# A change to a kernel

A Trainium2 kernel in raw Bass. Each change is traced through the code before it is run; then its result is given, and at the end why.

## The inputs

From the reference program:

~~~python
kernel_name = 'mk_adaln_d2_jaxref_r8_0e26ff'
~~~

The reference program's inputs, by name, type and shape:

~~~text
L0_attn_x: float32 [4, 1024, 128]
L0_attn_W_in: float32 [128, 512]
L0_attn_b_in: float32 [512]
L0_attn_conv_w: float32 [256, 1, 4]
L0_attn_conv_b: float32 [256]
L0_attn_A: float32 [256, 16]
L0_attn_C: float32 [256, 16]
L0_attn_Dp: float32 [256]
L0_attn_W_out: float32 [256, 128]
L0_attn_b_out: float32 [128]
L0_ffn_w_ln1: float32 [128]
L0_ffn_Wq: float32 [128, 1024]
L0_ffn_Wkva: float32 [128, 48]
L0_ffn_Wkvb: float32 [16, 512]
L0_ffn_Wo: float32 [1024, 128]
L0_ffn_w_ln2: float32 [128]
L0_ffn_Wgate: float32 [128, 8]
L0_ffn_expert_bias: float32 [8]
L0_ffn_Wg: float32 [8, 128, 64]
L0_ffn_Wu: float32 [8, 128, 64]
L0_ffn_Wd: float32 [8, 64, 128]
L0_ffn_sWg: float32 [1, 128, 64]
L0_ffn_sWu: float32 [1, 128, 64]
L0_ffn_sWd: float32 [1, 64, 128]
L0_c: float32 [4, 128]
L0_wmod: float32 [128, 768]
L1_attn_Wd_q_w: float32 [128, 64]
L1_attn_Wd_q_b: float32 [64]
L1_attn_Wu_q_w: float32 [64, 128]
L1_attn_Wu_q_b: float32 [128]
L1_attn_Wq_r_w: float32 [64, 128]
L1_attn_Wq_r_b: float32 [128]
L1_attn_Wk_r_w: float32 [128, 128]
L1_attn_Wk_r_b: float32 [128]
L1_attn_Wd_kv_w: float32 [128, 64]
L1_attn_Wd_kv_b: float32 [64]
L1_attn_Wu_k_w: float32 [64, 128]
L1_attn_Wu_k_b: float32 [128]
L1_attn_Wu_v_w: float32 [64, 128]
L1_attn_Wu_v_b: float32 [128]
L1_attn_Wo_w: float32 [128, 128]
L1_attn_Wo_b: float32 [128]
L1_ffn_Wr: float32 [128, 8]
L1_ffn_W1: float32 [8, 128, 512]
L1_ffn_b1: float32 [8, 512]
L1_ffn_W2: float32 [8, 512, 128]
L1_ffn_b2: float32 [8, 128]
L1_ffn_fw1: float32 [128, 512]
L1_ffn_fb1: float32 [512]
L1_ffn_fw2: float32 [512, 128]
L1_ffn_fb2: float32 [128]
L1_c: float32 [4, 128]
L1_wmod: float32 [128, 768]
~~~

## The kernel

This version passes the check below. Parts that the changes do not touch are left out, as marked.

~~~python
import numpy as np
from contextlib import ExitStack, contextmanager
import concourse.bass as bass
from concourse import mybir
F32 = mybir.dt.float32
BF16 = mybir.dt.bfloat16
ALU = mybir.AluOpType
ACT = mybir.ActivationFunctionType
AX = mybir.AxisListType
B, T, D = 4, 1024, 128
N = B * T
E = 256
NS = 16
H = 16
HG = 4
NG = H // HG
# ... lines 17 to 153 left out
def mean_rows(pe, S, ps, sq, b):
    for k in range(4):
        for c in range(2):
            h, q = 4 * (b // 2) + k, 2 * (b % 2) + c
            at = b * T + c * CH + k * 128
            last = pe.matmul(ps[32 * q:32 * q + 32, 0:128], S.mean_sel[:, h, :], sq[:, at:at + 128], start=(h == 0), stop=(h == 2 * B - 1))
    return last
def spread_rows(pe, S, ps, rows, pair):
    for k in range(4):
        for q in range(4):
            h, at = 4 * pair + k, pair * 2 * T + q * CH + k * 128
            last = pe.matmul(ps[:, at:at + 128], S.spread[32 * q:32 * q + 32, h, :], rows[32 * q:32 * q + 32, :], start=True, stop=True)
# ... lines 166 to 215 left out
def rmsnorm(nc, S, src, dst, weight, name):
    with stage(nc) as ctx:
# ... lines 218 to 220 left out
        squared, meansq, root, inverted, spread = [semaphore(nc, ctx, f"{name}_{x}") for x in
# ... lines 222 to 468 left out
    for to, x in ((W.WqnT, "Wq_nT"), (W.Wo, "Wo0")):
# ... lines 470 to 472 left out
    for to, x in ((W.Wk, "WkA"), (W.Wl, "Wkv_l"), (W.cos, "cosP"), (W.sin, "sinP"), (W.one_row, "one_row"), (W.mask, "mask_wide"),
                  (W.sums, "sums_of0")):
        sp.dma_start(to[:, :], A[x]).then_inc(W.loaded, 16)
    sp.dma_start(W.Wq[:, :, 32:64], A["Wq_r"].rearrange("d (h r) -> d h r", r=32)).then_inc(W.loaded, 16)
def latent_attention(nc, S, A):
    with stage(nc) as ctx:
        xn = ctx.enter_context(nc.sbuf_tensor("xn0", [D, N], F32))
        rmsnorm(nc, S, S.hT, xn, "ln1", "rms1")
        latent_scores(nc, S, A, xn)
def latent_scores(nc, S, A, xn):
    R, M, KT, NGR = 16, 17, T // 128, B * NG
    NQ, NOB, NB, PR, NFIRST = 3, 4, 3, 4, 6
    STEPS = [(c, kt, max(c * CH, kt * 128), (c + 1) * CH - max(c * CH, kt * 128)) for c in range(2) for kt in range(4 * c + 4)]
    NI = len(STEPS)
    FIRST = sum(s[0] == 0 for s in STEPS)
    DIAGONAL = [i for i, (c, kt, q0, _) in enumerate(STEPS) if q0 == kt * 128]
    ND = len(DIAGONAL)
    NORM_AT = FIRST
    def turn_steps(n):
        return {3 if n == 0 else 2: 2 * n + 1, NI - 3: 2 * n + 2} if n + 1 < NGR else {2: 2 * n + 1}
    def key_units(b):
        return [("k", b, c) for c in range(2)] + [("v", b)]
    def query_units(n):
        return [("q", n, p, c) for c in range(2) for p in range(2)]
    def max_units(n, halves=range(2)):
        return [("max", n, qt, p, lo, min(CH, (qt + 1) * 128 - lo)) for c in halves for qt in range(c * KT // 2, (c + 1) * KT // 2)
                for p in range(2) for lo in range(0, (qt + 1) * 128, CH)]
    def phase_units(n):
        out = max_units(n + 1) if n + 1 < NGR else []
        extra = (key_units((n + 2) // NG) if n + 2 < NGR and (n + 2) % NG == 0 else []) + (query_units(n + 2) if n + 2 < NGR else [])
        for k, unit in enumerate(extra):
            out.insert(min(len(out), 1 + 2 * k), unit)
        if n % NG == 1 and n >= NG:
            for c in range(2):
                out.insert(len(out) - 3 + 2 * c, ("out", n // NG - 1, c))
        return out
    def cost(unit):
        return {"max": unit[-1], "v": CH, "out": 2 * CH}.get(unit[0], CH) + 64
    units = [("q", 0, p, 0) for p in range(2)] + max_units(0, (0,))
    units.insert(0, ("k", 0, 0))
    for k, unit in enumerate([("k", 0, 1), ("q", 0, 0, 1), ("q", 0, 1, 1), ("v", 0)]):
        units.insert(5 + 2 * k, unit)
    FIRST_HALF = len(units)
    TURN_FROM, SCORES_FROM = FIRST_HALF + 2, FIRST_HALF + 5
    first_parts = {2: (0, 1, 2), 9: (3,), 11: (4,), 13: (5,)}
    units += max_units(0, (1,))
    for k, unit in enumerate(query_units(1)):
        units.insert(SCORES_FROM + 1 + 4 * k, unit)
    phase_from = []
    for n in range(NGR):
        phase_from.append(len(units))
        units += phase_units(n)
    phase_from.append(len(units))
    tile_of, reduced_by, turn_of = [], {}, {}
    tiles = 0
    for unit in units:
        tile_of.append(tiles)
        tiles += 2 if unit[0] == "max" else 1
        if unit[0] in ("q", "k"):
            turn_of[unit] = len(turn_of)
        if unit[0] == "max":
            reduced_by[2 * unit[1] + unit[2] // (KT // 2)] = tiles
    v_tile = {unit[1]: t for unit, t in zip(units, tile_of) if unit[0] == "v"}
    out_tile = {unit[1]: t for unit, t in zip(units, tile_of) if unit[0] == "out"}
    emitted_by = {}
    edges = [(0, 0, 2, SCORES_FROM, phase_from[0])]
    edges += [(n, 3 if n == 0 else 1, NI if n + 1 < NGR else NI - 1, phase_from[n], phase_from[n + 1]) for n in range(NGR)]
    for n, first, last, lo, hi in edges:
        span = [n * NI + k for k in range(first, last + 1)]
        weight = [STEPS[k % NI][3] + 256 for k in span]
        total, at, share = sum(cost(u) for u in units[lo:hi]), lo, 0
        for k, w in zip(span, weight):
            share += w / sum(weight)
            while at < hi and sum(cost(u) for u in units[lo:at]) < share * total - 1:
                at += 1
            emitted_by[k] = at
    def emitted(n, i):
        return emitted_by.get(n * NI + i, SCORES_FROM)
    order = [("turn", 0)]
    for n in range(NGR):
        for i in range(NI):
            if i in turn_steps(n):
# ... lines 555 to 561 stand in the diff
            return ctx.enter_context(nc.sbuf_tensor("l_" + name, shape, dt))
        def sem(name):
            return semaphore(nc, ctx, "l_" + name)
        W = S.latent
        Wq, Wk, Wl, Wvo, cos, sin, one_row, mask = W.Wq, W.Wk, W.Wl, W.Wvo, W.cos, W.sin, W.one_row, W.mask
        Q = [sb(f"Q{i}", [128, 2, 2, CH]) for i in range(NQ)]
        Qh = [sb(f"Qh{i}", [128, 2, T], BF16) for i in range(2)]
        Ql = [sb(f"Ql{i}", [128, 2, T], BF16) for i in range(2)]
        K = [sb(f"K{i}", [128, T]) for i in range(2)]
        Kh = [sb(f"Kh{i}", [128, T], BF16) for i in range(2)]
        Kl = [sb(f"Kl{i}", [128, T], BF16) for i in range(2)]
        V = [sb(f"V{i}", [128, KT, M]) for i in range(B)]
        P = [sb(f"P{i}", [128, 2, CH]) for i in range(PR)]
        t1 = [sb(f"t1_{i}", [128, CH]) for i in range(2)]
        t2 = [sb(f"t2_{i}", [128, CH]) for i in range(2)]
        o = [sb(f"o{i}", [128, T]) for i in range(NOB)]
        packed = [sb(f"packed{i}", [128, T]) for i in range(3)]
        inv = [sb(f"inv{i}", [128, T]) for i in range(2)]
        flat = [sb(f"flat{i}", [128, HG * T // 128]) for i in range(2)]
        masked = [sb(f"masked{i}", [128, CH], BF16) for i in range(NB)]
        m_half, m_neg = sb("m_half", [128, 2, 2, 2, KT]), [sb(f"m_neg{c}", [128, 2, 2, KT // 2]) for c in range(2)]
        m_row = [sb(f"m_row{c}", [2 * KT, 128]) for c in range(2)]
        ps_st = [ctx.enter_context(nc.psum_tensor(f"l_ps_st{i}", [128, 2, CH], F32)) for i in range(2)]
        ps_t = ctx.enter_context(nc.psum_tensor("l_ps_t", [128, NB, CH], F32))
        ps_o = ctx.enter_context(nc.psum_tensor("l_ps_o", [128, CH], F32))
        absorbed, absorb_kept = sem("absorbed"), sem("absorb_kept")
        cleared, ones_set = sem("cleared"), sem("ones_set")
        tile_ready, tile_freed, summed = sem("tile_ready"), sem("tile_freed"), sem("summed")
        rotated, halved, split = sem("rotated"), sem("halved"), sem("split")
        split_first = sem("split_first")
        st_ready, consumed, selected, pv_done = sem("st_ready"), sem("consumed"), sem("selected"), sem("pv_done")
        m_ready, m_landed = sem("m_ready"), [sem("m_landed0"), sem("m_landed1")]
        m_turned = sem("m_turned")
        o_kept, sums_stored, flat_loaded, inverted = sem("o_kept"), sem("sums_stored"), sem("flat_loaded"), sem("inverted")
        inv_stored, inv_loaded, normed = sem("inv_stored"), sem("inv_loaded"), sem("normed")
        o_packed = sem("o_packed")
        spread_last, normed_last, out_made = sem("spread_last"), sem("normed_last"), sem("out_made")
        block = ctx.enter_context(nc.Block())
        def place(u):
            x, cols = units[u][1], slice(units[u][-1] * CH, (units[u][-1] + 1) * CH)
            if units[u][0] == "k":
                return K[x % 2][:, cols], Kh[x % 2][:, cols], Kl[x % 2][:, cols]
            p = units[u][2]
            return Q[x % NQ][:, units[u][-1], p, :], Qh[x % 2][:, p, cols], Ql[x % 2][:, p, cols]
        @block.sync
        def _(sp):
            def place_maxima(h):
                n, c = h // 2, h % 2
                sp.wait_ge(consumed, slot["turn", h] + 1)
                for a in range(2):
                    sp.dma_start(Q[n % NQ][64 * a:64 * a + 1, c, :, :].rearrange("x p (k c) -> x (p k) c", c=128),
# ... lines 613 to 623 stand in the diff
                sp.wait_ge(inv_stored, 16 * (n + 1))
                if n >= 4:
                    sp.wait_ge(normed, 2 * (n // 2 - 1))
# ... lines 627 to 639 stand in the diff
                    fetch_sums(n - 1)
                place_maxima(2 * n + 1)
                if n:
                    spread_sums(n - 1)
                if n + 1 < NGR:
                    place_maxima(2 * n + 2)
        @block.tensor
        def _(pe):
            def tile(k):
                return ps_t[:, k % NB, :]
            def emit(u):
                unit, t = units[u], tile_of[u]
                kind, x = unit[0], unit[1]
                held = t + (2 if kind == "max" else 1) - NB
                if held > 0:
                    pe.wait_ge(tile_freed, held)
                if kind == "max":
                    _, n, qt, p, lo, w = unit
                    r = turn_of["q", n, p, qt // 4]
                    if r < NFIRST:
                        pe.wait_ge(split_first, r + 1)
                    else:
                        pe.wait_ge(split, r - NFIRST + 1)
                    for x, (q, k) in enumerate(((Qh, Kh), (Qh, Kl), (Ql, Kh))):
                        for a in range(2):
                            rows = slice(64 * a, 64 * a + 64)
                            last = pe.matmul(tile(t + a)[:, 0:w], q[n % 2][rows, p, qt * 128:(qt + 1) * 128], k[n // NG % 2][rows, lo:lo + w],
                                             start=(x == 0), stop=(x == 2))
                    last.then_inc(tile_ready, 2)
                elif kind == "v":
                    for kt in range(KT):
                        last = pe.matmul(tile(t)[:, kt * R:(kt + 1) * R], xn[:, x * T + kt * 128:x * T + (kt + 1) * 128], Wl[:, :],
                                         start=True, stop=True)
                    last.then_inc(tile_ready, 1)
                elif kind == "out":
                    c = unit[2]
                    pe.wait_ge(normed, 4 * (x + 1))
                    for g in range(2):
                        last = pe.matmul(tile(t), Wvo[:, g, :], packed[(2 * x + g) % 3][:, c * CH:(c + 1) * CH],
                                         start=(g == 0), stop=(g == 1))
                    last.then_inc(tile_ready, 1)
                elif kind == "k":
                    pe.matmul(tile(t), Wk[:, :], xn[:, batch(x, unit[2])], start=True, stop=True)\
                      .then_inc(tile_ready, 1)
                else:
                    _, n, p, c = unit
                    h = (n % NG) * HG + 2 * p
                    pe.matmul(tile(t), Wq[:, h:h + 2, :].rearrange("d h r -> d (h r)"),
                              xn[:, batch(n // NG, c)], start=True, stop=True).then_inc(tile_ready, 1)
            def turn(h):
                x = slot["turn", h]
                if x >= 2:
                    pe.wait_ge(consumed, x - 1)
                pe.wait_ge(m_ready, h + 1)
                pe.transpose(ps_st[x % 2][0:2 * KT, 0, 0:128], m_neg[h % 2][:, :, :, :].rearrange("q a p k -> q (a p k)"), S.ident[:, :])\
                  .then_inc(m_turned, 1)
            def scores(n, i, p):
                c, kt, q0, w = STEPS[i]
                x = slot["s", n, i, p]
                if x >= 2:
                    pe.wait_ge(consumed, x - 1)
                if kt == 0 and p == 0:
                    pe.wait_ge(summed, turn_of["q", n, 1, c] + 1)
                    pe.wait_ge(m_landed[c], 32 * (n + 1))
                for a in range(2):
                    rows = slice(64 * a, 64 * a + 64)
                    last = pe.matmul(ps_st[x % 2][:, a, 0:w], K[n // NG % 2][rows, kt * 128:(kt + 1) * 128],
                                     Q[n % NQ][rows, c, p, q0 - c * CH:q0 - c * CH + w], start=True, stop=True)
                last.then_inc(st_ready, 1)
            def values(n, i):
                c, kt, q0, w = STEPS[i]
                pe.wait_ge(consumed, slot["s", n, i, 1] + 1)
                if i in DIAGONAL:
                    pe.wait_ge(selected, 2 * (n * ND + DIAGONAL.index(i) + 1))
                if kt == 0 and (n or i):
                    pe.wait_ge(o_kept, 2 * n + c)
                if i == 0 and n % NG == 0:
                    pe.wait_ge(tile_freed, v_tile[n // NG] + 1)
                final = i + 1 == NI or STEPS[i + 1][0] != c
                for j in range(HG):
                    last = pe.matmul(ps_o[32 * j:32 * j + M, q0 - c * CH:CH], V[n // NG][:, kt, :],
                                     P[(2 * (n * NI + i) + j // 2) % PR][:, j % 2, 0:w], start=(kt == 0), stop=final)
                last.then_inc(pv_done, 1)
            def spread_last_sums(c):
                pe.wait_ge(o_kept, 2 * (NGR - 1) + c + 1)
                if c == 0:
                    pe.wait_ge(tile_freed, tiles)
                else:
                    pe.wait_ge(normed_last, 2)
                pe.matmul(ps_t[:, 0, :], W.sums[:, :], o[(NGR - 1) % NOB][:, c * CH:(c + 1) * CH], start=True, stop=True)\
                  .then_inc(spread_last, 1)
            def out_last(c, last):
                cols = slice(c * CH, (c + 1) * CH)
                if last:
                    pe.wait_ge(normed_last, 2 * (c + 1))
                    pe.matmul(ps_t[:, 1 + c, :], Wvo[:, 2, :], o[(NGR - 1) % NOB][:, cols], start=False, stop=True).then_inc(out_made, 1)
                else:
                    pe.wait_ge(normed, 4 * B)
                    pe.matmul(ps_t[:, 1 + c, :], Wvo[:, 0, :], packed[(2 * B - 2) % 3][:, cols], start=True, stop=False)
                    pe.matmul(ps_t[:, 1 + c, :], Wvo[0:64, 1, :], packed[(2 * B - 1) % 3][0:64, cols], start=False, stop=False)
            pe.wait_ge(W.loaded, 16 * W.count)
            for g in range(NG):
                cols = slice(g * D, (g + 1) * D)
                last = pe.matmul(ps_st[0][:, 0, cols], W.WqnT[:, g, :], W.WkvbD[:, g, :], start=True, stop=True)
            for g in range(2):
                for h in range(2):
                    pe.matmul(ps_st[0][64 * h:64 * h + 64, 1, g * D:(g + 1) * D], W.WkvbP[:, 2 * g + h, :], W.Wo[:, 2 * g + h, :], start=True, stop=True)
            last = pe.matmul(ps_st[0][:, 1, 2 * D:3 * D], W.WkvbD[:, NG - 1, :], W.Wo[:, NG - 1, :], start=True, stop=True)
            last.then_inc(absorbed, 1)
            pe.wait_ge(absorb_kept, 2)
            pe.wait_ge(cleared, 2)
            pe.wait_ge(ones_set, B)
            for u in range(TURN_FROM):
                emit(u)
            turn(0)
            for u in range(TURN_FROM, SCORES_FROM):
                emit(u)
            for n in range(NGR):
                for i in range(NI):
                    if i in turn_steps(n):
                        turn(turn_steps(n)[i])
                    lo, hi = emitted(n, i - 1), emitted(n, i)
                    scores(n, i, 0)
                    for u in range(lo, min(lo + 1, hi)):
                        emit(u)
                    scores(n, i, 1)
                    for u in range(lo + 1, min(lo + 2, hi)):
                        emit(u)
                    if n + i:
                        values(n if i else n - 1, (i - 1) % NI)
                    for u in range(lo + 2, hi):
                        emit(u)
                    if n == NGR - 1 and i == FIRST + 1:
                        spread_last_sums(0)
                    if n == NGR - 1 and i == NI - 2:
                        out_last(0, False)
                        out_last(0, True)
            values(NGR - 1, NI - 1)
            spread_last_sums(1)
            out_last(1, False)
            out_last(1, True)
        @block.scalar
        def _(act):
            act.wait_ge(absorbed, 1)
            act.activation(Wq[:, :, 0:32], ps_st[0][:, 0, :].rearrange("d (h r) -> d h r", r=32), ACT.Identity).then_inc(absorb_kept, 1)
            act.activation(Wvo[:, :, :].rearrange("p g d -> p (g d)"), ps_st[0][:, 1, 0:3 * D], ACT.Identity).then_inc(absorb_kept, 1)
            def turned(h):
                act.wait_ge(m_turned, h + 1)
                if h >= 2:
                    act.wait_ge(m_landed[h % 2], 32 * (h // 2))
                act.activation(m_row[h % 2][:, :], ps_st[slot["turn", h] % 2][0:2 * KT, 0, 0:128], ACT.Identity).then_inc(consumed, 1)
# ... lines 791 to 797 stand in the diff
                if units[u][0] not in ("q", "k"):
                    return
                x, cols = units[u][1], slice(units[u][-1] * CH, (units[u][-1] + 1) * CH)
                act.wait_ge(summed, turn_of[units[u]] + 1)
                if units[u][0] == "k":
                    act.activation(Kh[x % 2][:, cols], K[x % 2][:, cols], ACT.Identity).then_inc(halved, 1)
                else:
                    act.activation(Qh[x % 2][:, units[u][2], cols], Q[x % NQ][:, units[u][-1], units[u][2], :], ACT.Identity).then_inc(halved, 1)
            for u in range(SCORES_FROM):
                halve(u)
            turned(0)
            for n in range(NGR):
                for i, (c, kt, q0, w) in enumerate(STEPS):
                    if i in turn_steps(n):
                        turned(turn_steps(n)[i])
                    for p in range(2):
                        e = 2 * (n * NI + i) + p
                        act.wait_ge(st_ready, e + 1)
                        if e >= PR:
                            act.wait_ge(pv_done, e // 2 - 1)
                        act.activation(P[e % PR][:, :, 0:w], ps_st[slot["s", n, i, p] % 2][:, :, 0:w], ACT.Exp, scale=0.125).then_inc(consumed, 1)
                    if i == 0 and n:
                        keep(n - 1, 1)
                    if i == FIRST:
                        keep(n, 0)
                    for u in range(emitted(n, i - 2), emitted(n, i - 1)):
                        halve(u)
            keep(NGR - 1, 1)
        @block.gpsimd
        def _(pool):
            for b in range(B):
                pool.memset(V[b][:, :, 0:1], 1.0).then_inc(ones_set, 1)
            def rotate(u):
                if units[u][0] not in ("q", "k"):
                    return
                x, r, cols = units[u][1], turn_of[units[u]], slice(units[u][-1] * CH, (units[u][-1] + 1) * CH)
                pool.wait_ge(tile_freed, tile_of[u] + 1)
                pool.tensor_tensor(t2[r % 2][:, :], t2[r % 2][:, :], sin[:, cols], ALU.mult).then_inc(rotated, 1)
                if units[u][0] == "q" and x >= NQ:
                    pool.wait_ge(st_ready, 2 * NI * (x - NQ + 1))
                if units[u][0] == "k" and x >= 2:
                    pool.wait_ge(st_ready, 2 * NI * NG * (x - 1))
                pool.wait_ge(rotated, r + 1)
                pool.tensor_tensor(place(u)[0], t1[r % 2][:, :], t2[r % 2][:, :], ALU.add).then_inc(summed, 1)
            def part(u):
                if units[u][0] not in ("q", "k"):
                    return
                whole, high, low = place(u)
                pool.wait_ge(halved, turn_of[units[u]] + 1)
                pool.tensor_tensor(low, whole, high, ALU.subtract).then_inc(split, 1)
# ... lines 848 to 855 stand in the diff
            for n in range(NGR):
                for i, (c, kt, q0, w) in enumerate(STEPS):
                    if i in DIAGONAL:
                        for p in range(2):
                            e = 2 * (n * NI + i) + p
                            pool.wait_ge(consumed, slot["s", n, i, p] + 1)
                            pool.affine_select(P[e % PR][:, :, 0:128], P[e % PR][:, :, 0:128], [[0, 2], [1, 128]], ALU.is_ge, 0.0,
                                               base=0, channel_multiplier=-1).then_inc(selected, 1)
                    if n % 2 == 1 and n >= 3 and i - NORM_AT in (0, 1):
                        norm((n - 3) // 2, i - NORM_AT)
                    if n == NGR - 1 and i - NORM_AT in (2, 3):
                        norm(2 * B - 1, i - NORM_AT - 2)
                    for u in range(emitted(n, i - 3), emitted(n, i - 2)):
                        part(u)
                    for u in range(emitted(n, i - 1), emitted(n, i)):
                        rotate(u)
        @block.vector
        def _(dve):
            dve.memset(m_half[:, :, :, :, :], -NEG).then_inc(cleared, 1)
            dve.memset(ps_o[:, :], 0.0).then_inc(cleared, 1)
            dve.wait_ge(cleared, 2)
            dve.wait_ge(W.loaded, 16 * W.count)
            def take(u):
                unit, t = units[u], tile_of[u]
                kind, x = unit[0], unit[1]
                ps = ps_t[:, t % NB, :]
                if kind == "max":
                    _, n, qt, p, lo, w = unit
                    for a in range(2):
                        ps = ps_t[:, (t + a) % NB, 0:w]
                        to = m_half[:, lo // CH, a, p, qt:qt + 1]
                        dve.wait_ge(tile_ready, t + a + 1)
                        if lo + w == (qt + 1) * 128:
                            dve.tensor_tensor_reduce(out=masked[(t + a) % NB][:, 0:w], in0=ps, in1=mask[:, CH - w:CH], scale=-1.0, scalar=-NEG,
                                                     op0=ALU.add, op1=ALU.min, accum_out=to).then_inc(tile_freed, 1)
                        else:
                            dve.tensor_reduce(to, ps, AX.X, ALU.max, negate=True).then_inc(tile_freed, 1)
                    return
                dve.wait_ge(tile_ready, t + 1)
                if kind == "v":
                    dve.tensor_copy(V[x][:, :, 1:M], ps[:, 0:KT * R].rearrange("q (k r) -> q k r", r=R)).then_inc(tile_freed, 1)
                elif kind == "out":
                    cols = batch(x, unit[2])
                    dve.tensor_tensor(S.hT[:, cols], S.hT[:, cols], ps, ALU.add).then_inc(tile_freed, 1)
                else:
                    c, r = unit[-1], turn_of[unit]
                    cols = slice(c * CH, (c + 1) * CH)
                    if r >= 2:
                        dve.wait_ge(summed, r - 1)
                    if kind == "k":
                        dve.scalar_tensor_tensor(out=t1[r % 2][:, :], in0=ps, scalar=one_row[:, 0:1], in1=cos[:, cols],
                                                 op0=ALU.add, op1=ALU.mult)
                    else:
                        dve.tensor_tensor(t1[r % 2][:, :], ps, cos[:, cols], ALU.mult)
                    dve.stream_shuffle(t2[r % 2][:, :], ps, [k ^ 1 for k in range(32)]).then_inc(tile_freed, 1)
            def settle(h):
                tiles = slice(h % 2 * KT // 2, (h % 2 + 1) * KT // 2)
                dve.wait_ge(tile_freed, reduced_by[h])
                if h >= 2:
                    dve.wait_ge(m_turned, h - 1)
                dve.tensor_tensor(m_neg[h % 2][:, :, :, :], m_half[:, 0, :, :, tiles], m_half[:, 1, :, :, tiles], ALU.min).then_inc(m_ready, 1)
            def invert(n):
                dve.wait_ge(flat_loaded, 16 * (n + 1))
                dve.reciprocal(flat[n % 2][:, :], flat[n % 2][:, :]).then_inc(inverted, 1)
            def part_first(r):
                u = [u for u in range(len(units)) if turn_of.get(units[u]) == r][0]
                whole, high, low = place(u)
                dve.wait_ge(halved, r + 1)
                dve.tensor_tensor(low, whole, high, ALU.subtract).then_inc(split_first, 1)
            def divide_last(c):
                n, cols = NGR - 1, slice(c * CH, (c + 1) * CH)
                dve.wait_ge(spread_last, c + 1)
                if c == 0:
                    dve.wait_ge(normed, 2 * (2 * B - 1))
                dve.reciprocal(inv[0][:, cols], ps_t[:, 0, :]).then_inc(normed_last, 1)
                dve.wait_ge(normed_last, 2 * c + 1)
                dve.tensor_tensor(o[n % NOB][:, cols], o[n % NOB][:, cols], inv[0][:, cols], ALU.mult).then_inc(normed_last, 1)
            def add_last(c):
                cols = batch(B - 1, c)
                dve.wait_ge(out_made, c + 1)
# ... lines 936 to 962 left out
    for to, x in ((W.Wd[:, 0, :], "Wd_q"), (W.Wd[:, 1, :], "Wd_kv"), (W.bd[0:64, :], "bd_q"), (W.bd[64:128, :], "bd_kv"),
                  (W.Wu[:, 0, :], "Wq_r1"), (W.Wu[:, 1, :], "Wu_q"), (W.Wk[:, :], "Wk_r1"), (W.Wkv[64:128, 0, :], "Wu_k"), (W.Wkv[64:128, 1, :], "Wu_v"), (W.bv[:, :], "bvG"),
                  (W.cos[:, :], "cos1"), (W.sin[:, :], "sin1"), (W.sums[:, :], "sums_of")):
        sp.dma_start(to, A[x]).then_inc(W.loaded, 16)
    sp.dma_start(W.Wo[:, :, :], A["WoG1"].rearrange("p (g d) -> p g d", g=2)).then_inc(W.loaded, 16)
def head_attention(nc, S, A):
    M, KT, NGR, MP = 9, T // 128, B * NG, 3
    QP, KP = (0, 0, 0, 1, 1, 2), (0, 1, 2, 0, 1, 0)
    D6 = 8 * len(QP)
    NI, NPAIR = 2 * KT, KT * HG
    HALF = NPAIR // 2
    LEAD, TURNS, INVERT_AT = 8, (6, 14), 8
    NB, PR, NBUF, NOB, NLOAD, MIX = 3, 4, 4, 4, 12, 16
# ... lines 976 to 994 left out
    sums1 = nc.dram_tensor("sums1", [NGR, 128, T], F32).ap()
    inv1 = nc.dram_tensor("inverse_sums1", [NGR, HG, T], F32).ap()
    with stage(nc) as ctx:
# ... lines 998 to 1003 left out
        G = S.heads
# ... lines 1005 to 1007 left out
        o = [sb(f"o{i}", [128, T]) for i in range(NOB)]
        packed = [sb(f"packed{i}", [128, T]) for i in range(2)]
        inv = [sb(f"inv{i}", [128, T]) for i in range(2)]
        xc, sq, rows = o[NOB - 2:], inv, [sb(f"rows{b}", [D, 128]) for b in range(2)]
        flat = [sb(f"flat{i}", [128, HG * T // 128]) for i in range(2)]
        moved = sb("moved", [D, T])
        m_half = sb("m_half", [128, 2, HG, KT])
        m_neg = [sb(f"m_neg{c}", [128, HG, KT // 2]) for c in range(2)]
        m_rest = [sb(f"m_rest{c}", [128, HG, KT // 2]) for c in range(2)]
        m_parts = [sb(f"m_parts{c}", [128, HG, MP, KT // 2], BF16) for c in range(2)]
        m_row = [sb(f"m_row{c}", [HG * MP * KT // 2, 128], BF16) for c in range(2)]
# ... lines 1019 to 1028 left out
        o_kept, sums_stored, flat_loaded, inverted = sem("o_kept"), sem("sums_stored"), sem("flat_loaded"), sem("inverted")
        inv_stored, inv_loaded, normed, joined = sem("inv_stored"), sem("inv_loaded"), sem("normed"), sem("joined")
        o_packed = sem("o_packed")
        block = ctx.enter_context(nc.Block())
        @block.sync
        def _(sp):
# ... lines 1035 to 1039 left out
            def place_maxima(n, c):
                sp.wait_ge(consumed, item["turn", 2 * n + c] + 1)
                for j in range(HG):
# ... lines 1043 to 1045 left out
            def fetch_sums(n):
                sp.wait_ge(o_kept, 2 * n + 2)
                sp.dma_start(sums1[n], o[n % NOB][:, :]).then_inc(sums_stored, 16)
                sp.wait_ge(sums_stored, 16 * (n + 1))
                if n >= 2:
                    sp.wait_ge(inv_stored, 16 * (n - 1))
                sp.dma_start(flat[n % 2][:, :], sums1[n, 8:128:32].rearrange("j (x t) -> j x t", x=32)).then_inc(flat_loaded, 16)
            def spread_sums(n):
                sp.wait_ge(inverted, n + 1)
                sp.dma_start(inv1[n].rearrange("j (x t) -> (j x) t", x=32), flat[n % 2][:, :]).then_inc(inv_stored, 16)
# ... lines 1056 to 1059 left out
                if n:
                    sp.wait_ge(o_packed, 16 * n)
                at = 32 * (n % NG)
                sp.dma_start(inv[n // NG % 2][at:at + 32, :], inv1[n].unsqueeze(1).broadcast_to([HG, 8, T])).then_inc(inv_loaded, 16)
                sp.dma_start(packed[n // NG % 2][at:at + 32, :], sums1[n].rearrange("(j r) t -> j r t", r=32)[:, 0:8, :]).then_inc(o_packed, 16)
# ... lines 1065 to 1083 left out
        def _(pe):
# ... lines 1085 to 1103 left out
            def output(key):
# ... lines 1105 to 1107 left out
                pe.matmul(to[:, 0, :], Wo[:, 0, :], packed[b % 2][:, c * CH:(c + 1) * CH], start=True, stop=True).then_inc(st_ready, 1)
# ... lines 1109 to 1121 left out
            def turn(h):
                to = free_slot(item["turn", h])
                pe.wait_ge(m_split, h + 1)
                pe.transpose(to[0:HG * MP * KT // 2, 0, 0:64].bitcast(BF16), m_parts[h % 2][:, :, :, :].rearrange("p j x k -> p (j x k)"),
                             S.ident_bf[:, :]).then_inc(m_turned, 1)
            def scores(n, i, p):
                c, kt = i // KT, i % KT
                to = free_slot(item["s", n, i, p])
                if kt == 0 and p == 0:
                    pe.wait_ge(m_landed[c], 16 * HG * (n + 1))
# ... lines 1132 to 1136 left out
            def values(n, i):
# ... lines 1138 to 1141 left out
                for j in range(HG):
                    last = pe.matmul(ps_o[32 * j:32 * j + M, :], V[b % 2][:, kt, g * HG + j, :],
# ... lines 1144 to 1156 left out
            def spread_last_sums(c):
# ... lines 1158 to 1162 left out
                pe.matmul(ps_max[:, 0, :], W.sums[:, :], o[(NGR - 1) % NOB][:, c * CH:(c + 1) * CH], start=True, stop=True)\
                  .then_inc(spread_last, 1)
            def out_last(c, last):
                cols = slice(c * CH, (c + 1) * CH)
                if last:
                    pe.wait_ge(normed_last, 2 * (c + 1))
                    pe.matmul(ps_max[:, 1 + c, :], Wo[:, 1, :], o[(NGR - 1) % NOB][:, cols], start=False, stop=True).then_inc(out_made, 1)
                else:
                    pe.wait_ge(normed, 2 * B)
                    pe.matmul(ps_max[:, 1 + c, :], Wo[0:96, 0, :], packed[(B - 1) % 2][0:96, cols], start=True, stop=False)
# ... lines 1173 to 1211 left out
        def _(act):
# ... lines 1213 to 1232 left out
            def turned(h):
                act.wait_ge(m_turned, h + 1)
                if h >= 2:
                    act.wait_ge(m_landed[h % 2], 16 * HG * (h // 2))
                act.activation(m_row[h % 2][:, :], ps_st[item["turn", h] % 2][0:HG * MP * KT // 2, 0, 0:64].bitcast(BF16), ACT.Identity)\
                   .then_inc(consumed, 1)
            def keep(n, c):
                act.wait_ge(pv_done, n * NI + (c + 1) * KT)
                if n >= NOB:
                    act.wait_ge(sums_stored, 16 * (n - NOB + 1))
                act.activation(o[n % NOB][:, c * CH:(c + 1) * CH], ps_o[:, :], ACT.Identity).then_inc(o_kept, 1)
# ... lines 1244 to 1286 left out
        def _(pool):
            def norm(b, c):
                cols, hi = slice(c * CH, (c + 1) * CH), 128 if b < B - 1 else 96
                groups = hi // 32 + NG * b
                pool.wait_ge(inv_loaded, 16 * groups)
                pool.wait_ge(o_packed, 16 * groups)
                pool.tensor_tensor(packed[b % 2][0:hi, cols], packed[b % 2][0:hi, cols], inv[b % 2][0:hi, cols], ALU.mult).then_inc(normed, 1)
# ... lines 1294 to 1334 left out
        def _(dve):
# ... lines 1336 to 1341 left out
            def invert(n):
                dve.wait_ge(flat_loaded, 16 * (n + 1))
                dve.reciprocal(flat[n % 2][:, :], flat[n % 2][:, :]).then_inc(inverted, 1)
# ... lines 1345 to 1359 left out
            def divide_last(c):
# ... lines 1361 to 1364 left out
                dve.reciprocal(inv[B % 2][:, cols], ps_max[:, 0, :]).then_inc(normed_last, 1)
                dve.wait_ge(normed_last, 2 * c + 1)
                dve.tensor_tensor(o[n % NOB][:, cols], o[n % NOB][:, cols], inv[B % 2][:, cols], ALU.mult).then_inc(normed_last, 1)
# ... lines 1368 to 1392 left out
def route(nc, S, A, src, comb):
    name = "r0_"
    with stage(nc) as ctx:
# ... lines 1396 to 1411 left out
        NLOAD = 3
        @block.sync
        def _(sp):
            sp.dma_start(Wg[:, :], A["Wgate"]).then_inc(loaded, 16)
            sp.dma_start(number[:, :], A["number"].partition_broadcast(128)).then_inc(loaded, 16)
            sp.dma_start(bias[:, :], A["gate_b"].partition_broadcast(128)).then_inc(loaded, 16)
# ... lines 1418 to 1445 left out
        def _(dve):
# ... lines 1447 to 1452 left out
            def over(x):
                return x.unsqueeze(2).broadcast_to([128, NT, X])
            def every(x):
                return x.unsqueeze(1).broadcast_to([128, NT, X])
# ... lines 1457 to 1482 left out
def head_state(nc, ctx, S):
    def sb(name, shape, dt=F32):
        return ctx.enter_context(nc.sbuf_tensor("h_" + name, shape, dt))
    G = S.heads = State()
# ... lines 1487 to 1493 left out
    G.ones_set, G.q_stored, G.k_stored = [semaphore(nc, ctx, "h_" + x) for x in ("ones_set", "q_stored", "k_stored")]
    G.loads = [semaphore(nc, ctx, f"h_loads{i}") for i in range(G.NBUF)]
    G.swapped = [semaphore(nc, ctx, f"h_swapped{i}") for i in range(2)]
    G.q1 = nc.dram_tensor("q1_parts", [B, 3, 128, T], BF16).ap()
    G.k1 = nc.dram_tensor("k1_parts", [B, 3, 128, T], BF16).ap()
def swap_rows(eng, S, u):
    G = S.heads
    for k in range(4):
        eng.dma_start(G.b[u][k:128:4, :], G.a[u][k ^ 2:128:4, :]).then_inc(G.swapped[u], 16)
def mix_turn(eng, S, b, u, done, base):
    G, W = S.heads, S.head
    a, t = G.a[u], G.b[u]
    at = base + (1 - u) * (G.MIX // 2)
# ... lines 1507 to 1509 left out
    eng.wait_ge(done, at + 2)
    eng.tensor_tensor(a[:, :], a[:, :], t[:, :], ALU.add).then_inc(done, 1)
def mix_split(eng, S, b, u, done, base):
    G = S.heads
    a, w, parts = G.a[u], G.u[u], G.parts[u]
    at = base + (1 - u) * (G.MIX // 2)
    eng.wait_ge(done, at + 3)
# ... lines 1517 to 1519 left out
    eng.wait_ge(done, at + 4)
    eng.tensor_copy(parts[:, 0, :], a[:, :]).then_inc(done, 1)
    eng.wait_ge(done, at + 5)
    eng.tensor_tensor(a[:, :], a[:, :], parts[:, 0, :], ALU.subtract).then_inc(done, 1)
    eng.wait_ge(done, at + 6)
    eng.tensor_copy(parts[:, 1, :], a[:, :]).then_inc(done, 1)
    eng.wait_ge(done, at + 7)
    eng.tensor_tensor(parts[:, 2, :], a[:, :], parts[:, 1, :], ALU.subtract).then_inc(done, 1)
def keep_parts(eng, S, b, u, done, count):
    G = S.heads
    eng.wait_ge(done, count)
    eng.dma_start((G.q1, G.k1)[u][b].rearrange("n p t -> p n t"), G.parts[u][:, :, :]).then_inc((G.q_stored, G.k_stored)[u], 16)
def load_part(eng, S, n, u):
    G = S.heads
    eng.wait_ge((G.q_stored, G.k_stored)[u], 16 * (n // NG + 1))
    src, to = (G.q1, G.k1)[u][n // NG], (G.Q, G.K)[u][n % G.NBUF]
    for a in range(2):
        lo, row = 64 * a, (n % NG) * 32 + 16 * a
        rows = src[:, row:row + 16, :].rearrange("n (r p) t -> n r (p t)", p=2)
        for count in (3, 2, 1):
            part = rows[0:count] if u else rows[3 - count].unsqueeze(0).broadcast_to([count, 8, 2 * T])
# ... lines 1541 to 1577 left out
def gated_weights(nc, ctx, S):
    NP = X // 2 + 1
# ... lines 1580 to 1585 left out
def load_gated_weights(sp, S, A):
    W, NP = S.gated, X // 2 + 1
    for to, x in ((W.Wg, "Wg"), (W.Wu, "Wu")):
        sp.dma_start(to[:, 0:NP - 1, :].rearrange("p n (a i) -> p (n a) i", a=2), A[x].rearrange("e d i -> d e i")).then_inc(W.loaded, 16)
    sp.dma_start(W.Wd[:, 0:NP - 1, :], A["Wd"].rearrange("(n a) i d -> (a i) n d", a=2)).then_inc(W.loaded, 16)
    for to, x in ((W.Wg[:, NP - 1, 0:64], "sWg"), (W.Wu[:, NP - 1, 0:64], "sWu"), (W.Wd[0:64, NP - 1, :], "sWd")):
        sp.dma_start(to, A[x][0]).then_inc(W.loaded, 16)
    sp.dma_start(W.pick[:, :, :], A["pick_e"].rearrange("e (n p) -> e n p", p=128)).then_inc(W.loaded, 16)
def gated_experts(nc, S, A, xn, comb):
    NC = N // CH
    NP = X // 2 + 1
    STEPS = NC * NP
    W, G, HW = S.gated, S.heads, S.head
    shift, scale = 0, 1
    guests = []
    for b in range(2):
        at = (2 * b + 2) * NP
        guests += [(at, "center", b), (at + 2, "rows", b), (at + 4, "spread", b)]
# ... lines 1604 to 1608 left out
    for at, x, b in guests:
        calls.setdefault(at, []).append((x, b))
# ... lines 1611 to 1811 left out
def row_scratch(nc, ctx, S):
    S.y_rows = nc.dram_tensor("y_rows", [2 * N + X * CAP, D], F32).ap()
# ... lines 1814 to 1827 left out
def load_capacity_weights(sp, S, A):
# ... lines 1829 to 1833 left out
    sp.dma_start(W.b2[:, :, :].rearrange("p e d -> p (e d)"), A["b2"].partition_broadcast(128)).then_inc(W.experts_loaded, 16)
# ... lines 1835 to 1837 left out
def capacity_experts(nc, S, A):
    F, NC, KN = 4, N // CH, 2 * NT
    SLOTS = X * CAP
    ST, NBLK, NV, NEARLY = SLOTS // 128, 8, 5, 6
# ... lines 1842 to 1848 left out
    x_rows = nc.dram_tensor("x_rows", [N, D], F32).ap()
    f_mask = nc.dram_tensor("f_mask", [1, N], BF16).ap()
    with stage(nc) as ctx:
# ... lines 1852 to 1863 left out
        G = rows[:, 0:ST * D].rearrange("p (j d) -> p j d", d=D)
# ... lines 1865 to 1878 left out
        inv, d, big, g, z, wslot = sb("inv", [128, NV, ST]), sb("d", [128, ST]), sb("big", [128, ST]), sb("g", [128, ST]), sb("z", [128, ST]), sb("wslot", [128, ST])
# ... lines 1880 to 1895 left out
        def _(sp):
# ... lines 1897 to 1902 left out
            sp.dma_start(mask[:, :], f_mask.partition_broadcast(128)).then_inc(mask_loaded, 16)
# ... lines 1904 to 2097 left out
        def _(dve):
# ... lines 2099 to 2104 left out
            def over_x(a):
                return a.unsqueeze(2).broadcast_to([128, NT, X])
            def per_t(a):
                return a.unsqueeze(1).broadcast_to([128, NT, X])
# ... lines 2109 to 2138 left out
            link(dve.tensor_tensor(slot[:, :, :], count[:, :, :], base[:, :].unsqueeze(2).broadcast_to([128, X, NT]), ALU.add))
            link(dve.tensor_tensor(over[:, :, :], elig[:, :, :], over[:, :, :], ALU.subtract))
            link(dve.tensor_tensor(over[:, :, :], over[:, :, :], notfb[:, :].unsqueeze(1).broadcast_to([128, X, NT]), ALU.mult))
# ... lines 2142 to 2159 left out
            link(dve.tensor_tensor(hot_j[:, :, :], iota_b[:, 0:ST].unsqueeze(1).broadcast_to([128, KN, ST]),
                                   j_b[:, :].unsqueeze(2).broadcast_to([128, KN, ST]), ALU.is_equal))
            for v in range(NV):
                link(dve.tensor_tensor(J[:, :, v, :], hot_j[:, :, :], V[:, v, :].unsqueeze(2).broadcast_to([128, KN, ST]), ALU.mult))
            for q in range(NBLK):
                m = slice(q * KN // NBLK, (q + 1) * KN // NBLK)
                dve.tensor_tensor(hot_p[:, m, :], iota_b[:, :].unsqueeze(1).broadcast_to([128, KN // NBLK, 128]),
                                  p_b[:, m].unsqueeze(2).broadcast_to([128, KN // NBLK, 128]), ALU.is_equal).then_inc(hot_made, 1)
            dve.wait_ge(inverted, NBLK)
            link(dve.tensor_copy(inv[:, :, :].rearrange("p v j -> p (v j)"), ps_t[0][:, 0:NV * ST]))
            link(dve.scalar_tensor_tensor(out=d[:, :], in0=inv[:, 0, :], scalar=float(NT), in1=inv[:, 1, :], op0=ALU.mult, op1=ALU.add))
# ... lines 2171 to 2175 left out
            link(dve.tensor_tensor(wslot[:, :], inv[:, 2, :], inv[:, 3, :], ALU.add))
            link(dve.tensor_tensor(wslot[:, :], wslot[:, :], inv[:, 4, :], ALU.add))
# ... lines 2178 to 2260 left out
def layout(i):
# ... lines 2262 to 2280 left out
    a = {
# ... lines 2282 to 2287 left out
        "WkvbD": np.stack([np.concatenate([beside(np.zeros((32, 32 * j + 1)), i["L0_ffn_Wkvb"][:, (g * HG + j) * 32:(g * HG + j + 1) * 32].T,
                                                  np.zeros((32, 111 - 32 * j))) for j in range(HG)]) for g in range(NG)], axis=1).reshape(128, NG * D),
        "WkvbP": np.stack([np.concatenate([beside(np.zeros((32, 16 * j)), i["L0_ffn_Wkvb"][:, (g * HG + j) * 32:(g * HG + j + 1) * 32].T,
                                                  np.zeros((32, 48 - 16 * j))) for j in range(HG)]) for g in range(NG)], axis=1).reshape(128, NG * 64),
# ... lines 2292 to 2299 left out
        "WoG1": beside(i["L1_attn_Wo_w"], beside(i["L1_attn_Wo_w"][96:].reshape(HG, 8 * D), np.zeros((HG, 24 * D))).reshape(128, D)), "Wr": i["L1_ffn_Wr"], "b2": i["L1_ffn_b2"].reshape(1, X * D), "W1": i["L1_ffn_W1"], "W2": i["L1_ffn_W2"],
# ... lines 2301 to 2335 left out
def kernel(**inputs):
# ... lines 2337 to 2340 left out
    for name, a in layout(inputs).items():
        arrays["in_" + name] = a
        A[name] = nc.dram_tensor("in_" + name, a.shape, mybir.dt.from_np(a.dtype), kind="ExternalInput").ap()
    A["out"] = nc.dram_tensor("out_xT", (D, N), F32, kind="ExternalOutput").ap()
# ... lines 2345 to 2347 left out
~~~

## The check

Each version is built for the chip and then run in the instruction-level simulator with its race detector on. The run must end, and the outputs must be finite and agree with the reference within bounds. A version can fail by a data race, a semaphore race, a deadlock, NaN or inf, wrong values, a read of memory that it has not written, or a refusal by the build. The simulator fills memory that was never written with NaN and refuses most reads of bytes that still belong to an earlier tile.

## Change 1, to the kernel above

~~~diff
--- before.py
+++ after.py
@@ -555,7 +555,7 @@
                 order.append(("turn", turn_steps(n)[i]))
             order += [("s", n, i, p) for p in range(2)]
     slot = {x: k for k, x in enumerate(order)}
-    sums0 = nc.dram_tensor("sums0", [NGR, HG, T], F32).ap()
+    sums0 = nc.dram_tensor("sums0", [NGR, 128, T], F32).ap()
     inv0 = nc.dram_tensor("inverse_sums0", [NGR, HG, T], F32).ap()
     with stage(nc) as ctx:
         def sb(name, shape, dt=F32):
@@ -613,11 +613,11 @@
                                  m_row[c][a * KT:(a + 1) * KT, :]).then_inc(m_landed[c], 16)
             def fetch_sums(n):
                 sp.wait_ge(o_kept, 2 * n + 2)
-                sp.dma_start(sums0[n], o[n % NOB][0:128:32, :]).then_inc(sums_stored, 16)
+                sp.dma_start(sums0[n], o[n % NOB][:, :]).then_inc(sums_stored, 16)
                 sp.wait_ge(sums_stored, 16 * (n + 1))
                 if n >= 2:
                     sp.wait_ge(inv_stored, 16 * (n - 1))
-                sp.dma_start(flat[n % 2][:, :], sums0[n].rearrange("j (x t) -> (j x) t", x=32)).then_inc(flat_loaded, 16)
+                sp.dma_start(flat[n % 2][:, :], sums0[n, 0:128:32].rearrange("j (x t) -> j x t", x=32)).then_inc(flat_loaded, 16)
             def spread_sums(n):
                 sp.wait_ge(inverted, n + 1)
                 sp.dma_start(inv0[n].rearrange("j (x t) -> (j x) t", x=32), flat[n % 2][:, :]).then_inc(inv_stored, 16)
@@ -627,13 +627,11 @@
                 if n >= 6:
                     sp.wait_ge(tile_ready, out_tile[(n // 2 - 3) // 2] + 1)
                 if n:
-                    sp.wait_ge(o_packed, 16 * HG * n)
-                for j in range(HG):
-                    at = 64 * (n % 2) + R * j
-                    sp.dma_start(packed[n // 2 % 3][at:at + R, :], o[n % NOB][32 * j + 1:32 * j + 1 + R, :]).then_inc(o_packed, 16)
-                for j in range(HG):
-                    at = 64 * (n % 2) + R * j
-                    sp.dma_start(inv[n // 2 % 2][at:at + R, :], inv0[n, j].partition_broadcast(R)).then_inc(inv_loaded, 16)
+                    sp.wait_ge(o_packed, 16 * n)
+                    sp.wait_ge(inv_loaded, 16 * n)
+                at = 64 * (n % 2)
+                sp.dma_start(inv[n // 2 % 2][at:at + 64, :], inv0[n].unsqueeze(1).broadcast_to([HG, R, T])).then_inc(inv_loaded, 16)
+                sp.dma_start(packed[n // 2 % 3][at:at + 64, :], sums0[n].rearrange("(j r) t -> j r t", r=32)[:, 1:1 + R, :]).then_inc(o_packed, 16)
             place_maxima(0)
             for n in range(NGR):
                 if n:
@@ -791,7 +789,6 @@
             def keep(n, c):
                 act.wait_ge(pv_done, n * NI + (NI if c else FIRST))
                 if n >= NOB:
-                    act.wait_ge(o_packed, 16 * HG * (n - NOB + 1))
                     act.wait_ge(sums_stored, 16 * (n - NOB + 1))
                 act.activation(o[n % NOB][:, c * CH:(c + 1) * CH], ps_o[:, :], ACT.Identity).then_inc(o_kept, 1)
             def halve(u):
@@ -848,8 +845,8 @@
             def norm(w, c):
                 cols, hi = slice(c * CH, (c + 1) * CH), 128 if w < 2 * B - 1 else 64
                 groups = 2 * w + hi // 64
-                pool.wait_ge(inv_loaded, 16 * HG * groups)
-                pool.wait_ge(o_packed, 16 * HG * groups)
+                pool.wait_ge(inv_loaded, 16 * groups)
+                pool.wait_ge(o_packed, 16 * groups)
                 pool.tensor_tensor(packed[w % 3][0:hi, cols], packed[w % 3][0:hi, cols], inv[w % 2][0:hi, cols], ALU.mult).then_inc(normed, 1)
             for u in range(SCORES_FROM):
                 rotate(u)
~~~

### Trace

1. Hunks in order.
- Hunk 1: DRAM `sums0` grows from [NGR, HG, T] to [NGR, 128, T]; `inv0` stays [16, 4, 1024].
- Hunk 2: `fetch_sums` stores all 128 rows of `o[n % NOB]`, and loads `flat` from rows 0, 32, 64, 96 of `sums0[n]` as a [4, 32, 32] view. Semaphores: `sums_stored`, `flat_loaded`.
- Hunk 3: `spread_sums` replaces four `packed` DMAs and four `inv` DMAs by one each. `packed` now reads `sums0[n]` instead of `o`. Waits become `o_packed` 16n plus a new `inv_loaded` 16n.
- Hunk 4: `keep` loses its `o_packed` wait and keeps `sums_stored`.
- Hunk 5: `norm` waits for 16 * groups on both semaphores.

2. Is every byte of the wider store written? The store reads `o[n % NOB][:, :]`, 128 rows by 1024. `keep(n, c)` writes `o[n % NOB][:, c * CH:(c + 1) * CH]` from `ps_o[:, :]`, all 128 partitions, for c = 0 and 1. `ps_o` rows 32j+17 to 32j+31 are never named by a matmul, since the output is `ps_o[32 * j:32 * j + M, ...]` with M = 17. They come from `dve.memset(ps_o[:, :], 0.0)`, which PE waits for with `pe.wait_ge(cleared, 2)`. The PSUM page of the Trainium skill says that clearing written-bits leaves data in place, so those rows stay 0. The store waits `o_kept` 2n + 2, which covers both halves of group n. Every stored byte is defined.

3. Do the values land in the same places? Sums sit in row 32j, since `V[b][:, :, 0:1]` is set to 1.0 and `V[x][:, :, 1:M]` holds the 16 values.
- `sums0[n, 0:128:32]` takes rows 0, 32, 64, 96. The view "j (x t) -> j x t" with x = 32 gives 4 × 32 × 32 = 4096 elements in order j, x, t. `flat` is [128, HG * T // 128] = [128, 32], also 4096; partition 32j + x receives the same elements as the old "(j x) t".
- `inv0[n]` is stored back with "(j x) t" from `flat`, unchanged, so row j holds inverse sums of head j.
- `sums0[n].rearrange("(j r) t -> j r t", r=32)[:, 1:1 + R, :]` gives rows 32j+1 to 32j+16, R = 16. The old source was `o[32 * j + 1:32 * j + 1 + R]`. The destination rows at + 16j + r match the old `at = 64 * (n % 2) + R * j`.
- `inv0[n].unsqueeze(1).broadcast_to([HG, R, T])` repeats row j 16 times into at + 16j to at + 16j + 15, as the partition broadcast did.
Layout is preserved.

4. Are the new operands legal? Each pairs a 2-D SBUF side with a 3-D DRAM side of equal element count: 128 × 32 against 4 × 32 × 32, and 64 × 1024 against 4 × 16 × 1024. The SBUF side steps partitions in dim 0 only, so the DMA page's warning about later dims stepping partitions does not apply. The zero step is on a source; the DMA page allows a source to repeat. `head_attention` builds the same forms in `sums1[n, 8:128:32].rearrange("j (x t) -> j x t", x=32)` and `inv1[n].unsqueeze(1).broadcast_to([HG, 8, T])`, so the builder accepts unequal ranks of equal order. Descriptors are far below 65,535 per engine. DRAM growth is to 16 × 128 × 4096 B = 8 MiB; SBUF does not grow.

5. Is the DRAM round trip ordered? For n = 0: at loop trip 1, `fetch_sums(0)` issues the store, then `sp.wait_ge(sums_stored, 16)`, then the flat load. `spread_sums(0)` is later in the same SP program, so its read of `sums0[0]` follows that wait. For n = 7 the wait is 128; for n = 14 (last, called at trip 15) it is 240. Each n has its own `sums0[n]`, so no DRAM slice is rewritten. `inv0[n]` is stored and SP waits `inv_stored` 16 * (n + 1) before the broadcast read. Closed by those two waits.

6. Can `o` be overwritten while a DMA still reads it? The old `o_packed` wait guarded reads of `o` by the packed copies. These now read DRAM, so the only DMA reader of `o[n % 4]` is the store. `keep(4)` waits `sums_stored` 16, so store 0 has landed. `keep(9)` waits 96, stores 0 to 5. `keep(15)` waits 192, stores 0 to 11, which covers slot 3's earlier holder 11. Stores are issued one at a time, since SP waits for each before going on, so the value 192 cannot be met by later increments. The removed wait had no remaining reader to protect.

7. Could one increment stand in for another on `inv_loaded` or `o_packed`? Each is incremented by one DMA per group. Before group n both `sp.wait_ge(o_packed, 16 * n)` and `sp.wait_ge(inv_loaded, 16 * n)` hold, so at most one DMA per semaphore is in flight. Trip n = 1 waits 16 and 16; n = 14 waits 224 and 224; the final count is 240. This meets the DMA page's warning about two DMAs in flight sharing one semaphore.

8. Do `norm` counts fit? groups = 2w + hi // 64. For w = 0: 2 groups, wait 32, after spreads 0 and 1. For w = 3: 8 groups, 128. For w = 7: hi = 64, 15 groups, 240, exactly the final total. A count left at 16 * HG would have hung; both lines were changed. The printed users of the two semaphores in this stage are SP and `norm`, and both now use the new scale.

9. Do `packed` and `inv` reuse stay guarded? For n ≥ 4, `normed` 2 * (n // 2 - 1): n = 4 waits 2, norm(0) complete, freeing `inv[0]`. n = 14 waits 12, norm(5) complete, freeing `inv[1]`. For n ≥ 6, `tile_ready` of the "out" unit covers the PE's read of `packed[n // 2 % 3]`: n = 6 waits for out of batch 0, which reads packed 0 and 1. These waits precede both DMAs, so putting `inv` first changes nothing. `divide_last` writes `inv[0]` after `normed` 14, norm(6); the group-14 load goes to `inv[1]`.

10. Does a new cycle arise? The added `inv_loaded` wait is on DMAs already issued by SP. `norm(0)` runs at pool n = 3, needing spreads 0 and 1, done by SP trip 2. `spread_sums(4)` at SP trip 5 needs `norm(0)`. `keep` now waits for an earlier event than before, which only loosens ACT. `flat[n % 2]` still waits `inv_stored` 16 * (n - 1), and `spread_sums(n)` separates consecutive `flat_loaded` increments. No cycle.

11. Weighing: the riskiest new access is the `packed` read of `sums0[n]` with the dropped `o_packed` wait in `keep`. The first is closed by `sp.wait_ge(sums_stored, 16 * (n + 1))`, the second by `act.wait_ge(sums_stored, 16 * (n - NOB + 1))`. Counts, layouts and operand forms all agree, so the forecast is a pass.

Verdict before the run: it passes the check (chance of passing: 96 in 100).

### Result

The version passed the check.

## Why change 1 passed

A near version failed with a semaphore race:

~~~text
SemaphoreRace: SP (I-1819) increments semaphore 125:l_inv_loaded from 32 to 48 and is not ordered after Pool (I-9539)'s wait for it >= 32, which can be met by SP (I-1786) (incremented it to 16), SP (I-1802) (incremented it to 32) and also by SP (I-1802) (incremented it to 32) and this update: on hardware the wait may pass after either.
~~~

From that version to this one:

~~~diff
--- before.py
+++ after.py
@@ -629,4 +629,5 @@
                 if n:
                     sp.wait_ge(o_packed, 16 * n)
+                    sp.wait_ge(inv_loaded, 16 * n)
                 at = 64 * (n % 2)
                 sp.dma_start(inv[n // 2 % 2][at:at + 64, :], inv0[n].unsqueeze(1).broadcast_to([HG, R, T])).then_inc(inv_loaded, 16)
~~~

The change could most easily have broken at `inv_loaded`, which now receives one 16-increment per group. Pool's first `norm` runs `pool.wait_ge(inv_loaded, 16 * groups)` with `groups` = 2, so it waits for 32. The `normed` guard starts only at `n >= 4`, so it does not hold back group 2.

The near version lacks `sp.wait_ge(inv_loaded, 16 * n)`. Its remaining wait on `o_packed` is for a different DMA and here does not order group 2's increment after the `inv_loaded` increments of groups 0 and 1. Group 2's increment can therefore arrive while an earlier group's is incomplete. The message names this pair: the SP increment from 32 to 48, and Pool's wait for 32, which groups 1 and 2 (I-1802 and I-1819) can meet without group 0 (I-1786).

With the added line, SP waits for 32 before issuing group 2's `inv` DMA, so nothing from that DMA can help meet Pool's wait. The deciding rule comes from the message. The DMA page of the Trainium skill agrees: two in-flight DMAs sharing a semaphore can fill the count early.

The kernel before the change also had no SP wait on `inv_loaded`, and incremented it by four DMAs per group. It passed. The near version on a chip: not run.

The trace in hindsight. The forecast was right. Step 7 decided it: both semaphores are waited to 16n before group n adds to them, and it named both lines. Recounted: groups 0 to 14 give a final count of 240, `norm` waits 32, 128 and 240 for w = 0, 3 and 7, and `keep(15)` waits 192. Step 6 correctly found that the dropped `o_packed` wait has no remaining reader to protect. The pass settles in the simulator that the full 128-row store reads defined bytes (step 2) and that the new operand forms build (step 4). No step rested on a left-out line that decides the case.

To carry over. When copies are merged and their waits rescaled, check for each DMA semaphore that the next DMA's increment is ordered after the increments that a wait on it counts, as when the issuer first waits for the previous full count, or after that wait itself; here the wait on the sibling copy's semaphore alone did not give this order.
